# A change to a kernel

A Trainium2 kernel in raw Bass. Each change is traced through the code before it is run; then its result is given, and at the end why.

## The inputs

From the reference program:

~~~python
kernel_name = 'mk_gnn_resnorm_d4_gnn_r8_03eb74'
~~~

The reference program's inputs, by name, type and shape:

~~~text
x: float32 [1250, 1024]
src: int32 [21250]
dst: int32 [21250]
edge_type_8: int32 [21250]
L0_gnn_W: float32 [1024, 1024]
L0_gnn_b: float32 [1024]
L1_gnn_W_self0: float32 [1024, 1024]
L1_gnn_W_neigh0: float32 [1024, 1024]
L1_gnn_b0: float32 [1024]
L1_gnn_W_self1: float32 [1024, 1024]
L1_gnn_W_neigh1: float32 [1024, 1024]
L1_gnn_b1: float32 [1024]
L2_gnn_rms_w: float32 [1024]
L2_gnn_W_down: float32 [1024, 256]
L2_gnn_Wl: float32 [256, 256]
L2_gnn_Wr: float32 [256, 256]
L2_gnn_att: float32 [4, 64]
L2_gnn_W_up: float32 [256, 1024]
L3_gnn_weight: float32 [8, 1024, 1024]
L3_gnn_root: float32 [1024, 1024]
L3_gnn_bias: float32 [1024]
L3_gnn_w_gate: float32 [2048, 1024]
L3_gnn_b_gate: float32 [1024]
~~~

## The kernel

This version passes the check below. Parts that the changes do not touch are left out, as marked.

~~~python
from contextlib import ExitStack
import concourse.bass as bass
from concourse import mybir
F32 = mybir.dt.float32
F32R = mybir.dt.float32r
F16 = mybir.dt.float16
I32 = mybir.dt.int32
ALU = mybir.AluOpType
ACT = mybir.ActivationFunctionType
AX = mybir.AxisListType
N = 1250
D = 1024
NT = 10
EP = 128
ET = 167
E_LAST = 41
NREL = 8
ROWS = [128] * 9 + [98]
HW = [640, 610]
HC = [[(0, 384), (384, 256)], [(0, 384), (384, 226)]]
CH = [(0, 418), (418, 416), (834, 416)]
TPAD = 1280
RPAD = 10240
LN_EPS = 1e-5
RMS_EPS = 1e-6
NEG = -3.0e38
XS = 1024.0
KB = 1024
BASE = 16512
NX, NL, NZ, NB, NPT, NA, LAG = 4, 4, 10, 3, 11, 3, 5
NG, LAST_B = 3, (ET - 1) // NB
ORDER = ([0] * 9 + [0, 1] * 9 + [1, 2, 0] * ET)[:ET]
TURN_D = (8, 9, 2, 3, 4, 5, 6, 7, 0, 1)
HALVES = [(h, rel) for rel in range(NREL) for h in range(2)]
NBR = 4
NFR = 4
YS = 56.0
BH = 2 * NBR
NW = 8 * (16 - BH) + 16
UP_AT = {max(2 * r - 3, 0): r for r in range(1, NBR)}
NS, NU = 11, 4
SX2 = 248
HS = 1024 * YS
NMX = 16 * (NREL - NBR)
FOLD = [range(3 * n - 3, 3 * n) if 0 < n < 9 else range(24 + 40 * (n - 9) // 11, 24 + 40 * (n - 8) // 11) if n else range(0)
        for n in range(20)]
TALL = [NT] * BH
def behind(t):
    return min(max(int((t - 6) / (4.3 * NB)), 0), LAST_B)
SPLIT2 = [behind(17.3 * (n - 2) - 10) for n in range(16)]
SPLIT_WA = [behind(17.3 * (n + 1) - 10) for n in range(16)]
SPLIT_SLAB = [behind((215, 215, 232, 232, 250, 250, 250, 250, 267, 267, 267)[q] if q < NS else
                     270 + 5.5 * sum(TALL[:(q - NS) // 8]) + 2.75 * TALL[(q - NS) // 8]
                     + 0.343 * TALL[(q - NS) // 8] * ((q - NS) % 8 + 1)) for q in range(16 * NBR)]
SPLIT_X2 = [behind(SX2)] * 4 + [behind(SX2) + 1] * 4
PIECES = [list(range(b + min(max(b - 24, 0), NMX - LAST_B - 1), b + 1 + min(max(b - 23, 0), NMX - LAST_B - 1)))
          for b in range(LAST_B + 1)]
EARLY_MX = {0: ((1, 0),), 1: ((1, 1), (1, 2)), 3: ((2, 0),), 4: ((2, 1),), 5: ((2, 2),), 6: ((3, 0),), 7: ((3, 1),), 8: ((3, 2),)}
class Signal:
    counted = False
    def __init__(self, h, step=1):
        self.h, self.step, self.n, self.at, self.total = h, step, 0, {}, 0
    def tick(self, *key):
        self.n += self.step
        self.at[key] = self.n
        return self.h, self.step
    def __call__(self, *key):
        return self.h, self.at[key] if Signal.counted else self.at.get(key, 0)
    def now(self):
        return self.h, self.n
class Banks:
    def __init__(self, tiles, nothing):
        self.tiles, self.of, self.former, self.out = tiles, {}, {}, {None: (nothing, 0)}
        self.start()
    def start(self):
        self.turn, self.holds = 0, [None] * 8
    def take(self, *key, n=8, b=None):
# ... lines 78 to 84 left out
    def at(self, *key):
        return self.tiles[self.of.get(key, 0)]
# ... lines 87 to 93 left out
    def wait_ge(self, h, v):
        if v > self.seen.get(h, 0):
            self.seen[h] = v
            self.e.wait_ge(h, v)
# ... lines 98 to 103 left out
def dedupe_groups(t0, n):
    return [list(range(g, min(g + 4, t0 + n))) for g in range(t0, t0 + n, 4)]
DUP0, DUP1 = ([(ts, slice(t0, min(t0 + n, ET)) if ts[-1] == min(t0 + n, ET) - 1 else None)
               for t0 in range(0, ET, n) for ts in dedupe_groups(t0, min(n, ET - t0))] for n in (17, 34))
def program(nc, x, xt, src, dst, ety, w0, b0, ws0, wn0, bb0, ws1, wn1, bb1, rmsw, wdown, wl, wr, att, wup, wupt,
            wrel, wslab, root, bias, wgate, bgate, out):
    ctx = ExitStack()
    with ctx:
        def at(name, shape, dt, kb):
            return nc.alloc_sbuf_tensor_at(name, shape, dt, offset=BASE + int(kb * KB))
        def dram(name, shape, dt=F32):
            return nc.dram_tensor(name, shape, dt, kind="Internal").ap()
        T0 = [dram(f"T0_{i}", (TPAD, N)) for i in range(3)]
        TR = dram("TR", (RPAD, N))
        EM = dram("EM", (TPAD, N * 4))
# ... lines 119 to 128 left out
        UD = dram("UD", (NBR, N, D))
        VD = dram("VD", (NBR, 2, 128, D))
# ... lines 131 to 137 left out
        def landed(name):
            s = Signal(ctx.enter_context(nc.semaphore(name)), 16)
            signals.append(s)
            return s
        P, V, A, G = steps("tensor_done"), steps("vector_done"), steps("scalar_done"), steps("gpsimd_done")
        edges, t0_fill0, b_in = landed("edges"), landed("t0_fill0"), landed("b_in")
        paced = [landed(f"paced{i}") for i in range(2)]
        tr_fill, em_fill = [landed(f"tr_fill{i}") for i in range(2)], landed("em_fill")
        t0_add, tr_add = [landed(f"t0_add{i}") for i in range(3)], landed("tr_add")
        slab_in, bd_out = [landed(f"slab_in{i}") for i in range(5)], landed("bd_out")
        x_in, x1_out = [landed(f"x_in{i}") for i in range(NX)], [landed(f"x1_out{i}") for i in range(NX)]
        w_in, t_out = [landed(f"w_in{i}") for i in range(2)], [landed(f"t_out{i}") for i in range(5)]
        t_in, h_in = [landed(f"t_in{i}") for i in range(5)], [landed(f"h_in{i}") for i in range(NL)]
        z_in, x2_out = [landed(f"z_in{i}") for i in range(NZ)], [landed(f"x2_out{i}") for i in range(NZ)]
        rf_in, vf_out = [landed(f"rf_in{i}") for i in range(6)], [landed(f"vf_out{i}") for i in range(3)]
        up_in, up_out = landed("up_in"), landed("up_out")
        ww_in = [[landed(f"ww_in{layer}{i}") for i in range(2)] for layer in range(2)]
        wd_in, wlr_in, xl_out, ed_out = landed("wd_in"), landed("wlr_in"), landed("xl_out"), landed("ed_out")
        w2_in, wut_in = [landed(f"w2_in{i}") for i in range(3)], landed("wut_in")
        xw_out, ww_out = [landed(f"xw_out{i}") for i in range(3)], [landed(f"ww_out{i}") for i in range(2)]
# ... lines 158 to 164 stand in the diff
        sx_in = landed("sx_in")
        ws_in, gd_out, gd_in = [landed(f"ws_in{i}") for i in range(6)], landed("gd_out"), landed("gd_in")
        tr_in, w3_in = [landed(f"tr_in{i}") for i in range(NA)], [landed(f"w3_in{i}") for i in range(3)]
        xs_in, out_put = [landed(f"xs_in{i}") for i in range(3)], [landed(f"out_put{i}") for i in range(8)]
        psum = Banks([ctx.enter_context(nc.psum_tensor(f"ps{i}", [128, 512], F32)) for i in range(8)], P.h)
        ident = at("ident", [128, 128], F32, 0)
        lmask = at("lmask", [128, 128], F32, 0.5)
        zero_w = at("zero_w", [128, N], F32, 200.46875)
        bc = at("bc", [128, D], F32, 3)
        ei = at("ei", [EP, 3, ET], I32, 7)
        cnt = at("cnt", [EP, 2, ET], F32, 9)
        adr = at("adr", [EP, 2, ET], I32, 10.375)
        cg = at("cg", [EP, ET], F32, 9)
        dg = at("dg", [128, NT], F32, 17.96875)
        ef = at("ef", [EP, 3, ET], F32, 11.75)
        key = at("key", [EP, 2, ET], F32, 13.75)
        dup = at("dup", [EP, 2, ET], F32, 15.125)
# ... lines 182 to 184 left out
        onesf = at("onesf", [128, 2], F32, 17.59375)
# ... lines 186 to 193 left out
        t10 = at("t10", [128, 10], F32, 18.21875)
# ... lines 195 to 200 left out
        O = 19.5
# ... lines 202 to 244 left out
        atb = at("atb", [128, 256], F32, O + 171)
        zg = at("zg", [128, 9, 256], F32, O + 102.5)
        zg9 = at("zg9", [128, 1, 256], F32, 1)
        ed = at("ed", [128, NT, 4], F32, O + 187.5)
        wraw2 = [at(f"wraw2{i}", [128, 8, 128], F32, O + 172.25 + 4 * i) for i in range(3)]
        whl2 = [at(f"whl2{i}", [128, 2, 8, 128], F32R, O + 78.5 + 8 * i) for i in range(3)]
        wus = at("wus", [128, 2, 8, 256], F32R, O + 111.5)
        xw_t = [at(f"xw_t{i}", [128, 418], F32, 1 + 1.65625 * i) for i in range(3)]
        wa_t = at("wa_t", [128, 256], F32, 6)
        wb_t = [at(f"wb_t{i}", [128, 2, 2, 128], F32R, 11.75 + 2 * i) for i in range(2)]
        sw = [at(f"sw{i}", [128, 512], F32, O + 172.25 + 2 * ((i + 2) % 6)) for i in range(6)]
        sl = [at(f"sl{i}", [128, 2, 512], F16, kb) for i, kb in enumerate(
            [O + v for v in (103.5, 107.5, 160.25, 164.25, 86.5, 90.5, 94.5, 98.5, 78.5, 82.5)] + [11.75])]
        ue = [at(f"ue{i}", [128, 512], F32, kb) for i, kb in enumerate((1, 3, 5, O + 168.25))]
        wmx = at("wmx", [128, 16 * NBR], F32, 17)
        sx = at("sx", [128, 4, 128], F32, O + 148)
        wmx2 = at("wmx2", [128, NMX], F32, 16)
        isc = at("isc", [128, NREL], F32, 17)
        sbw = at("sbw", [128, 3, NBR], F32, 17.3125)
        xk = at("xk", [128, 8, N], F32, O + 39.25)
        x16 = at("x16", [128, 8, 2, N], F16, O)
        rsx = at("rsx", [128, NBR, NT], F32, 17.25)
        sc = at("sc", [128, NREL], F32, 17.40625)
        smx = at("smx", [128, NREL + 1], F32, 17.4375)
        gl = [at(f"gl{i}", [EP, NB, 256], F32, O + 129 + NB * i) for i in range(NG)]
        gr = [at(f"gr{i}", [EP, NB, 256], F32, O + 139 + NB * i) for i in range(NG)]
        ee = at("ee", [EP, ET, 4], F32, O + 184.5)
        eb = [at(f"eb{i}", [128, N, 4], F32, O + (0, 19.75, 90)[i]) for i in range(3)]
        m1 = at("m1", [128, 625, 4], F32, O + 110)
        m2 = at("m2", [128, 313, 4], F32, O + 119.875)
        m3 = at("m3", [128, 157, 4], F32, O + 124.875)
        pb = [at(f"pb{i}", [128, N], F32, O + 40 + 4.90625 * i) for i in range(6)]
        pt = [at(f"pt{i}", [128, 4, 128], F32, O + 128 + 2 * i) for i in range(NPT)]
        gn = at("gn", [128, NT, 256], F32, O + 160.25)
        gT = at("gT", [128, 2, N], F32, O + 80)
        wu = at("wu", [128, 2, D], F32, O + 180.25)
        mx = at("mx", [128, 3, 4], F32, O + 69.5)
        rd = at("rd", [128, 2, 4], F32, O + 69.5625)
        z3 = [at(f"z3{i}", [128, D], F32, O + 4 * i) for i in range(NT)]
        back, mid = (O + 40, O) if NBR % 2 == 0 else (O, O + 40)
        mh16 = at("mh16", [128, 8, 640], F16, mid)
        ml16 = at("ml16", [128, 8, 640], F16, mid + 20)
        whl16 = [at(f"whl16{i}", [128, 2, 8, 128], F16, O + (105, 113, 172.25)[i]) for i in range(3)]
        mh = at("mh", [128, 8, 640], F32R, mid)
        ml = at("ml", [128, 8, 640], F32R, mid + 20)
        xhb = at("xhb", [128, NT, D], F16, back)
        xob = at("xob", [128, NT, D], F16, back + 20)
        x3p = [[at(f"x3p{i}{t}", [128, D], F16, (13, 8.5, *(O + 4 * m for m in range(8)))[i] + 2 * t) for t in range(2)]
               for i in range(NT)]
        a16 = [at(f"a16{i}", [128, NT, 640], F16, O + 80 + 12.5 * i) for i in range(2)]
        acc = at("acc", [128, 8, N], F32, O + 121)
        wraw = [at(f"wraw{i}", [128, 8, 128], F32, O + 160.25 + 4 * i) for i in range(3)]
        whl = [at(f"whl{i}", [128, 2, 8, 128], F32R, O + (105, 113, 172.25)[i]) for i in range(3)]
        ar = [at(f"ar{i}", [128, 640], F32, 1 + 2.5 * i) for i in range(NA)]
# ... lines 299 to 312 left out
        on = [at(f"on{i}", [128, D], F32, O + 80 + 4 * i) for i in range(2)]
# ... lines 314 to 321 left out
        tiles3 = [wrel[rel, o] for h, rel in HALVES[BH:] for o in range(8)] + [wgate[0][o] for _ in range(2) for o in range(8)]
        TILES = [[[5 * h, 5 * h + 1, 5 * h + 2], [5 * h + 3, 5 * h + 4]] for h in range(2)]
        def groups_of(k0):
            return list(range(4 * k0, min(4 * k0 + 4, NT)))
        def four(ps, r):
            return ps[:, :].rearrange("p (m c) -> p m c", m=4)[:, :, 0:r]
        def tensor(pe):
# ... lines 329 to 378 left out
            sum_of(ps[:, 0:256], [(onesf[:, 0:1].broadcast_to([128, 128]), upt[:, k, :]) for k in range(8)]).then_inc(*P.tick("wmean"))
            more = iter(DUP1)
            for n in range(20):
# ... lines 382 to 384 left out
                for q in FOLD[n]:
# ... lines 386 to 453 left out
            for layer in range(2):
                for q in range(4):
# ... lines 456 to 469 left out
                    if layer == 0 and q == 0:
# ... lines 471 to 473 left out
                        pe.transpose(ps[0:NBR, 0:128], smx[:, 0:NBR], ident[:, :]).then_inc(*P.tick("bmx"))
                    if layer == 0 and q == 1:
# ... lines 476 to 478 left out
                        pe.matmul(ps[:, 0:NBR], smx[0:NBR, NREL:].broadcast_to([NBR, 128]), ident[0:NBR, 0:NBR], start=True,
# ... lines 480 to 538 left out
            for g in range(BH):
                tall = TALL[g]
                for m0 in (0, tall // 2):
                    for m in range(m0, m0 + tall // 2):
                        psum.take("u", g, m)
                    for k in range(8):
                        t = sl[(8 * g + k) % NS]
# ... lines 546 to 561 left out
            P.at["s8",] = P.n
            for g, (i, h) in enumerate(heads):
                r, s = ROWS[i], (4 * i + h) % 6
                w.wait_ge(*A("exp", i, h))
                for k0 in range(3):
                    ps = psum.take("pt", i, h, k0, n=6)
                    w.wait_ge(*psum.empty("pt", i, h, k0))
                    turn(ps, [(ps[0:ROWS[k], 128 * m:128 * m + r], pb[s][0:r, 128 * k:128 * k + ROWS[k]], ident[0:r, 0:r])
                              for m, k in enumerate(groups_of(k0))]).then_inc(*P.tick("pt", i, h, k0))
                def weighted_sum(g):
# ... lines 572 to 576 left out
                    w.wait_ge(*A("pt", i, h))
                    w.wait_ge(*V("pt", i, h))
                    sum_of(psum.at("att", i)[0:r, 65 * h:65 * h + 65],
                           [(pt[(3 * g + k // 4) % NPT][0:ROWS[k], k % 4, 0:r], xlx[0:ROWS[k], k, h, :])
# ... lines 581 to 640 left out
            def weigh(n, h, o, o0, cn, more=()):
                t, high, low = (whl16, mh16, ml16) if n < 16 else (whl, mh, ml)
                t, c = t[(8 * (n - BH) + o) % 3], slice(o0, o0 + cn)
                return [p for k in range(8) for p in ((t[:, 0, k, :], high[:, k, c]), (t[:, 0, k, :], low[:, k, c]),
                                                      (t[:, 1, k, :], high[:, k, c]))] + list(more)
            def weigh_sum(ps, n, h, o, c, cn, pairs):
                w.wait_ge(*V("w3", 8 * (n - BH) + o))
# ... lines 648 to 663 left out
            def count(n, h, av):
# ... lines 665 to 667 left out
                for c, (o0, cn) in enumerate(HC[h]):
                    ps = psum.take("cnt", n, c)
                    w.wait_ge(*psum.empty("cnt", n, c))
                    sum_of(ps[:, 0:cn], [(ones_h[:, :], asum[n // BH][:, 0, o0:o0 + cn])] if n > 0 else
                           [(ones_h[0:ROWS[k], :], av[0:ROWS[k], k, o0:o0 + cn]) for k in range(NT)]).then_inc(
                        *P.tick("cnt", n, c))
            for n, (h, rel) in enumerate(HALVES[0:BH]):
# ... lines 675 to 691 left out
                if n % 2 == 0 and rel + 1 < NBR:
                    build(rel + 1)
            w.wait_ge(*xd_in("x3"))
            for n, (h, rel) in enumerate(HALVES):
                if n < BH:
# ... lines 697 to 764 left out
        def vector(dve):
# ... lines 766 to 831 left out
            for n in range(20):
# ... lines 833 to 836 left out
                for q in FOLD[n]:
# ... lines 838 to 841 left out
            dve.tensor_copy(onesb[:, :], onesf[:, 0:1].broadcast_to([128, 128])).then_inc(*V.tick("onesb"))
            dve.memset(deg[:, :], 1.0).then_inc(*V.tick())
            w.wait_ge(*V.now())
            dve.tensor_reduce(out=smx[:, 0:NBR], in_=wmx[:, :].rearrange("p (r q) -> p r q", r=NBR), axis=AX.X,
                              op=ALU.max).then_inc(*V.tick("wmx"))
            for k in range(NT):
# ... lines 848 to 854 left out
                if k == 0:
                    w.wait_ge(*up_out("up"))
                    for f in vf_out:
                        w.wait_ge(*f("last"))
# ... lines 859 to 887 left out
            rsqrt(dve, w, dis[:, :], deg[:, :], t10[:, :], "dis")
# ... lines 889 to 1061 left out
            for s in x1_out:
                w.wait_ge(*s("last"))
            w.wait_ge(*bd_out("bd"))
            for layer in range(2):
# ... lines 1066 to 1070 left out
                for q in range(4):
# ... lines 1072 to 1088 left out
                    if layer == 0 and q == 0:
                        w.wait_ge(*P("bmx"))
                        dve.tensor_reduce(out=smx[0:NBR, NREL:], in_=psum.at("bmx")[0:NBR, 0:128], axis=AX.X, op=ALU.max).then_inc(
                            *psum.taken_out(V, "bmx"))
                        w.wait_ge(*V.now())
                        dve.tensor_scalar(out=smx[0:NBR, NREL:], in0=smx[0:NBR, NREL:], scalar1=1e-30, scalar2=1.0 / YS,
                                          op0=ALU.max, op1=ALU.mult).then_inc(*V.tick("bmx"))
                    if layer == 0 and q == 1:
                        w.wait_ge(*P("bsc"))
                        dve.tensor_copy(sbw[:, 1, :], psum.at("bsc")[:, 0:NBR]).then_inc(*psum.taken_out(V, "bsc"))
# ... lines 1099 to 1132 left out
            dve.tensor_tensor(t10[:, :], rsd[:, :], rsd[:, :], ALU.mult).then_inc(*V.tick())
            w.wait_ge(*V.now())
            dve.tensor_tensor(t10[:, :], t10[:, :], mvb[:, :, 1], ALU.mult).then_inc(*V.tick())
            w.wait_ge(*V.now())
            dve.tensor_scalar(out=vpe[:, :], in0=t10[:, :], scalar1=RMS_EPS, scalar2=None, op0=ALU.add).then_inc(*V.tick("rmsv"))
            w.wait_ge(*V.now())
            w.wait_ge(*em_fill("em"))
            for i in range(NT):
                turned_rows("x2T", i)
                if i == 5:
                    rsqrt(dve, w, rms[:, :], vpe[:, :], t10[:, :], "rms")
            w.wait_ge(*V.now())
            w.wait_ge(*P("x2T", 9, 1))
            for s in x2_out:
                w.wait_ge(*s("last"))
# ... lines 1148 to 1165 left out
            for s in (*t_out, *t_in):
                w.wait_ge(*s("last"))
# ... lines 1168 to 1193 left out
            for s in (*t_out, *t_in):
                w.wait_ge(*s("last"))
# ... lines 1196 to 1200 left out
                V.at["wb_t", n] = V.n
            def low_slab(q):
                t = sl[q % NS]
                w.wait_ge(*A("slab", q))
                dve.scalar_tensor_tensor(out=t[:, 1, :], in0=sw[q % 6][:, :], scalar=sbw[:, 0, q // 16:q // 16 + 1],
                                         in1=t[:, 0, :], op0=ALU.mult, op1=ALU.subtract).then_inc(*V.tick("slab", q))
            def whole_rows(k):
                w.wait_ge(*P("xw", 15, 2))
                dve.tensor_tensor(xk[:, k, :], xth[:, k, :].bitcast(F32), xtl[:, k, :].bitcast(F32), ALU.add).then_inc(
                    *V.tick("xk", k))
            def low_rows(k):
                w.wait_ge(*A("x16", k))
                dve.scalar_tensor_tensor(out=x16[:, k, 1, :], in0=xk[:, k, :], scalar=XS, in1=x16[:, k, 0, :],
                                         op0=ALU.mult, op1=ALU.subtract).then_inc(*V.tick("x16", k))
            def largest(j):
                w.wait_ge(*sx_in(j))
                dve.tensor_reduce(out=wmx2[:, j:j + 1], in_=sx[:, :, :], axis=AX.XY, op=ALU.max,
                                  apply_absolute_value=True).then_inc(*V.tick("wmx2", j))
            for b, t0 in enumerate(range(0, ET, NB)):
                a, m = b % NG, min(NB, ET - t0)
                for j in PIECES[b][:-1]:
                    largest(j)
                zl_, zr_, to = gl[a][:, 0:m, :], gr[a][:, 0:m, :], ee[:, t0:t0 + m, :].rearrange("p m h -> p (m h)")
                w.wait_ge(*rows_in[a](b))
                dve.tensor_tensor(zl_, zl_, zr_, ALU.add).then_inc(*V.tick())
                w.wait_ge(*V.now())
                dve.scalar_tensor_tensor(out=zr_.rearrange("p m f -> p (m f)"), in0=zl_.rearrange("p m f -> p (m f)"),
                                         scalar=0.2, in1=zl_.rearrange("p m f -> p (m f)"), op0=ALU.mult,
                                         op1=ALU.max).then_inc(*V.tick())
                w.wait_ge(*V.now())
                dve.tensor_tensor(zl_, zr_, atb[0:EP, None, :].broadcast_to([EP, m, 256]), ALU.mult).then_inc(*V.tick())
                w.wait_ge(*V.now())
                dve.tensor_reduce(out=to, in_=zl_.rearrange("p m (h d) -> p (m h) d", h=4), axis=AX.X,
                                  op=ALU.add).then_inc(*V.tick())
                w.wait_ge(*V.now())
                w.wait_ge(*A("cg"))
                dve.tensor_tensor(ee[:, t0:t0 + m, :], ee[:, t0:t0 + m, :], cg[:, t0:t0 + m, None].broadcast_to([EP, m, 4]),
                                  ALU.add).then_inc(*V.tick("ee", b))
                for n in range(16):
                    if SPLIT_WA[n] == b:
                        beside(n)
                    if SPLIT2[n] == b and n >= 3:
                        low2(n)
                for k in range(8):
                    if SPLIT_X2[k] == b:
                        whole_rows(k)
                        if k % 4 > 0:
                            low_rows(k - 1)
                        if k % 4 == 3:
                            low_rows(k)
                for q in range(16 * NBR):
                    if SPLIT_SLAB[q] == b:
                        low_slab(q)
                largest(PIECES[b][-1])
            w.wait_ge(*V.now())
            dve.tensor_reduce(out=smx[:, NBR:NREL], in_=wmx2[:, :].rearrange("p (r q) -> p r q", q=16), axis=AX.X,
                              op=ALU.max).then_inc(*V.tick("smx"))
            V.at["s8",] = V.n
            def maxima0(h):
                r = ROWS[0]
                w.wait_ge(*em_in[0](0))
                dve.tensor_reduce(out=mx[0:r, 0, h:h + 1], in_=eb[0][0:r, :, h], axis=AX.X, op=ALU.max,
                                  negate=True).then_inc(*V.tick("mx", 0, h))
            def maxima(i, part):
                if not 0 < i < NT:
                    return
                r, a = ROWS[i], i % 3
                w.wait_ge(*V.now())
                if part == 0:
                    w.wait_ge(*em_in[a](i))
                    dve.tensor_tensor(m1[0:r, :, :], eb[a][0:r, 0:625, :], eb[a][0:r, 625:1250, :], ALU.max).then_inc(*V.tick())
                elif part == 1:
                    dve.tensor_tensor(m2[0:r, :, :], m1[0:r, 0:313, :], m1[0:r, 312:625, :], ALU.max).then_inc(*V.tick())
                else:
# ... lines 1275 to 1296 left out
            for s in (xl_out, ed_out, *xw_out, *ww_out):
                w.wait_ge(*s("last"))
            for h in range(4):
                maxima0(h)
            for g, (i, h) in enumerate(heads):
                r = ROWS[i]
                if h < 3:
                    n = (3 * g + 1) % NPT
                    w.wait_ge(*P("pt", i, h, 1))
                    if 3 * g + 1 >= NPT:
                        w.wait_ge(*P("att", *heads[(3 * g + 1 - NPT) // 3]))
                    dve.tensor_copy(pt[n][:, :, 0:r], four(psum.at("pt", i, h, 1), r)).then_inc(
                        *psum.taken_out(V, "pt", i, h, 1))
                n = (3 * g + 2) % NPT
                ps = psum.at("pt", i, h, 2)
                w.wait_ge(*P("pt", i, h, 2))
                if 3 * g + 2 >= NPT:
                    w.wait_ge(*P("att", *heads[(3 * g + 2 - NPT) // 3]))
                dve.tensor_copy(pt[n][0:128, 0:1, 0:r], four(ps, r)[0:128, 0:1]).then_inc(*V.tick())
                t = psum.taken_out(V, "pt", i, h, 2)
                V.at["pt", i, h] = V.n
                dve.tensor_copy(pt[n][0:98, 1:2, 0:r], four(ps, r)[0:98, 1:2]).then_inc(*t)
# ... lines 1319 to 1329 left out
            for s in em_in:
                w.wait_ge(*s("last"))
# ... lines 1332 to 1367 left out
            for h in range(2):
                for o in range(8):
                    n = 8 * h + o
                    if h == 1 and o == 0:
# ... lines 1372 to 1374 left out
                        for r in range(NBR):
                            dve.tensor_scalar(out=rsx[:, r, :], in0=rsd[:, :], scalar1=sc[:, r:r + 1], scalar2=None,
                                              op0=ALU.mult).then_inc(*V.tick("rsx"))
# ... lines 1378 to 1387 left out
            def low3(s):
                w.wait_ge(*A("w3", s))
                if s < 8 * (16 - BH):
                    rel, t = HALVES[BH + s // 8][1], whl16[s % 3]
# ... lines 1392 to 1402 left out
            def build(r):
                def rest(i, j):
# ... lines 1405 to 1408 left out
                    dve.scalar_tensor_tensor(out=yy[r % 2][0:rk, i, j, 1, :], in0=ty[a][0:rk, :], scalar=rsx[0:rk, r, i:i + 1],
# ... lines 1410 to 1424 left out
            def places(n, rel, h):
                for c, (o0, cn) in enumerate(HC[h]):
                    w.wait_ge(*P("cnt", n, c))
                    w.wait_ge(*V.now())
                    dve.tensor_scalar(out=ib[:, o0:o0 + cn], in0=psum.at("cnt", n, c)[:, 0:cn], scalar1=1.0,
                                      scalar2=sc[:, rel:rel + 1] if n < BH else 1.0, op0=ALU.max, op1=ALU.mult).then_inc(
# ... lines 1431 to 1433 left out
            def sum_counts(n, part):
                if n == 16:
                    return
                u, av, to = HW[HALVES[n][0]], a16[n % 2], asum[n // BH]
# ... lines 1438 to 1453 left out
            def add_to_acc(n, rel, h, o):
                for c, (o0, cn) in enumerate(HC[h]):
# ... lines 1456 to 1460 left out
                    if n >= BH:
# ... lines 1462 to 1486 left out
            for n, (h, rel) in enumerate(HALVES[0:BH]):
                places(n, rel, h)
                for o in range(8):
# ... lines 1490 to 1494 left out
                    if o == 4 and n == BH - 1:
                        low3(0)
                        low3(1)
                if n % 2 == 0 and rel + 1 < NBR:
                    build(rel + 1)
            for n, (h, rel) in enumerate(HALVES):
                if n < BH:
# ... lines 1502 to 1514 left out
                for o in range(8):
                    s = 8 * (n - BH) + o
# ... lines 1517 to 1537 left out
            for h in range(2):
# ... lines 1539 to 1545 left out
                for o in range(8):
                    s = 8 * (16 + h - BH) + o
# ... lines 1548 to 1579 left out
        def scalar(act):
# ... lines 1581 to 1607 left out
            for q in range(16 * NFR):
# ... lines 1609 to 1612 left out
                if q + 5 < 16 * NFR:
# ... lines 1614 to 1616 left out
            put_fold(2 * NFR - 1)
            for f in vf_out:
                f.at["last",] = f.n
# ... lines 1620 to 1652 left out
            for s in x1_out:
                s.at["last",] = s.n
# ... lines 1655 to 1729 left out
            for s in x1_out:
                w.wait_ge(*s("last"))
# ... lines 1732 to 1766 left out
            for s in t_out:
                s.at["last",] = s.n
# ... lines 1769 to 1782 left out
            for s in x2_out:
                s.at["last",] = s.n
# ... lines 1785 to 1794 left out
            for i in range(NT):
# ... lines 1796 to 1799 left out
                act.dma_start(XR[128 * i:128 * i + r, :], xrn[0:r, i, :]).then_inc(*xl_out.tick("last"))
# ... lines 1801 to 1805 left out
            for i in range(NT):
                r, a0 = ROWS[i], 128 * i * (N + 1)
                w.wait_ge(*V("ed", i))
                act.dma_start(diag[a0:a0 + (r - 1) * (N + 1) + 1:N + 1, :], ed[0:r, i, :]).then_inc(*ed_out.tick("last"))
            w.wait_ge(*V("cg"))
            act.activation(cg[:, :], cg[:, :], ACT.Ln).then_inc(*A.tick("cg"))
            for s in t_out:
                w.wait_ge(*s("last"))
            def high_slab(q):
                if q < 2:
                    w.wait_ge(*V("ed", 9))
                elif q < 4:
                    w.wait_ge(*xl_out("last"))
                    w.wait_ge(*V("ed", 9))
                elif q < NS - 1:
                    w.wait_ge(*P("wat", 13 + (q - 4) // 2))
                elif q == NS - 1:
                    for s in ww_out:
                        w.wait_ge(*s("last"))
                else:
                    w.wait_ge(*P("slab", q - NS))
                w.wait_ge(*slab_w[q % 6](q))
                w.wait_ge(*V("sbw"))
                act.mul(sl[q % NS][:, 0, :], sw[q % 6][:, :], sbw[:, 0, q // 16:q // 16 + 1]).then_inc(*A.tick("slab", q))
            def put_u(g, m):
                n, r, j, rm = sum(TALL[:g]) + m, g // 2, g % 2, ROWS[m]
                a, c = n % NU, slice(512 * j, 512 * j + 512)
                to = UD[r, 128 * m:128 * m + rm, c]
                w.wait_ge(*P("u", g, m))
                if n >= NU:
                    w.wait_ge(*u_out[a](n - NU))
                t = psum.taken_out(A, "u", g, m)
                act.mul(ue[a][0:rm, :], psum.at("u", g, m)[0:rm, :], sbw[0:rm, 2, r:r + 1]).then_inc(*t)
                w.wait_ge(*A.now())
                act.dma_start(to, ue[a][0:rm, :]).then_inc(*u_out[a].tick(n))
# ... lines 1841 to 1843 left out
            for n in range(16):
# ... lines 1845 to 1862 left out
                    w.wait_ge(*ww_out[a](n - 2))
                copy(wb_t[a][:, 0, :, :], psum.at("wat", n)[:, 0:256].rearrange("p (g c) -> p g c", g=2), "wb_t", n)
                if n > 0:
                    put_ww(n - 1)
                if n == 13:
                    for q in range(4):
                        high_slab(q)
                if n == 14:
                    for q in range(4, 8):
                        high_slab(q)
            for k in range(8):
                w.wait_ge(*V("xk", k))
                act.mul(x16[:, k, 0, :], xk[:, k, :], XS).then_inc(*A.tick("x16", k))
            put_ww(15)
            for s in (*xw_out, *ww_out):
                s.at["last",] = s.n
            for q in range(8, NS):
                high_slab(q)
            for s in xw_out:
                w.wait_ge(*s("last"))
            for g in range(BH):
                for m in range(TALL[g] // 2):
                    put_u(g, m)
                for q in range(8 * g + NS, min(8 * g + 8 + NS, 8 * BH)):
                    high_slab(q)
                for m in range(TALL[g] // 2, TALL[g]):
                    put_u(g, m)
            for s in u_out:
                s.at["last",] = s.n
            act.activation(t10[:, 0:1], onesf[:, 0:1], ACT.Exp).then_inc(*A.tick())
            A.at["s8",] = A.n
            def exponentials(i, h):
                r, a, n = ROWS[i], i % 3, (4 * i + h) % 6
                w.wait_ge(*em_in[a](i))
                w.wait_ge(*V("mx", i, h))
                if 4 * i + h >= 6:
                    w.wait_ge(*P("pt", *heads[4 * i + h - 6], 2))
                if h == 3:
                    w.wait_ge(*G("apart", i, h))
                act.activation(pb[n][0:r, :], pb[n][0:r, :] if h == 3 else eb[a][0:r, :, h], ACT.Exp, bias=mx[0:r, a, h:h + 1]).then_inc(*A.tick("exp", i, h))
            w.wait_ge(*V("ee", LAST_B))
            for h in range(3):
                exponentials(0, h)
            for g, (i, h) in enumerate(heads):
                r = ROWS[i]
                for k0 in range(1 if h < 3 else 2):
                    n = (3 * g + k0) % NPT
                    w.wait_ge(*P("pt", i, h, k0))
                    if 3 * g + k0 >= NPT:
                        w.wait_ge(*P("att", *heads[(3 * g + k0 - NPT) // 3]))
                    t = psum.taken_out(A, "pt", i, h, k0)
                    A.at["pt", i, h] = A.n
                    act.activation(pt[n][:, :, 0:r], four(psum.at("pt", i, h, k0), r), ACT.Copy).then_inc(*t)
                if g + 3 < len(heads):
                    exponentials(*heads[g + 3])
                if h == 3 and i > 0:
                    w.wait_ge(*P("gT", i - 1))
                    t = psum.taken_out(A, "gT", i - 1)
                    act.activation(gT[:, :, 128 * i - 128:128 * i], psum.at("gT", i - 1)[:, 0:256].rearrange(
                        "p (k c) -> p k c", k=2), ACT.Copy).then_inc(*t)
            w.wait_ge(*P("gT", 9))
            t = psum.taken_out(A, "gT", 9)
            A.at["gT", 9] = A.n
# ... lines 1926 to 1969 left out
            def build(r):
                w.wait_ge(*V("rsx"))
                for i in range(NT):
                    rk = ROWS[i]
                    for j in range(2):
                        w.wait_ge(*V("yt", r, i, j))
                        act.mul(yy[r % 2][0:rk, i, j, 0, :], ty[j][0:rk, :], rsx[0:rk, r, i:i + 1]).then_inc(
                            *A.tick("yh", r, i, j))
            def high3(s):
                w.wait_ge(*w3_in[s % 3](s))
                if s < 3:
                    w.wait_ge(*P("y3", NBR - 1, 9, 1))
                else:
                    m, o = (s - 3) // 8 + BH, (s - 3) % 8
                    w.wait_ge(*(P("wm", m, o, 1) if m < 16 else P("zg", m - 16, o, 1)))
                if s < 8 * (16 - BH):
                    rel = HALVES[BH + s // 8][1]
# ... lines 1987 to 1996 left out
            for n in range(BH):
# ... lines 1998 to 2001 left out
                if n % 2 == 0 and n // 2 + 1 < NBR:
# ... lines 2003 to 2005 left out
            for n, (h, rel) in enumerate(HALVES):
                if n < BH:
# ... lines 2008 to 2012 left out
                for o in range(8):
                    high3(8 * (n - BH) + o + 2)
# ... lines 2015 to 2040 left out
            for h in range(2):
# ... lines 2042 to 2048 left out
                for o in range(8):
                    if 8 * (16 + h - BH) + o + 2 < NW:
                        high3(8 * (16 + h - BH) + o + 2)
# ... lines 2052 to 2064 left out
        def gpsimd(pool):
# ... lines 2066 to 2078 left out
            pool.memset(onesf[:, :], 1.0).then_inc(*G.tick("const"))
# ... lines 2080 to 2084 left out
            def add_counts(table, n, t, bound):
                flat = table.rearrange("a b -> (a b)").rearrange("(c d) -> c d", d=1)
                return pool.indirect_dma_start(
                    out=flat, out_offset=bass.IndirectOffsetOnAxis(ap=adr[:, n, t:t + 1], axis=0),
                    in_=cnt[:, n, t:t + 1], in_offset=None, bounds_check=bound, oob_is_err=True, compute_op=ALU.add)
            for t, n in enumerate(ORDER):
# ... lines 2091 to 2097 left out
                add_counts(T0[n], 0, t, TPAD * N - 1).then_inc(*t0_add[n].tick(t))
            for s in t0_add:
                s.at["last",] = s.n
            for f in tr_fill:
                w.wait_ge(*f("tr"))
            def times(t):
                w.wait_ge(*bd_out("bd"))
                pool.indirect_dma_start(
                    out=cg[:, t:t + 1], out_offset=None, in_=BD.rearrange("a b -> (a b)").rearrange("(c d) -> c d", d=1),
                    in_offset=bass.IndirectOffsetOnAxis(ap=adr[:, 0, t:t + 1], axis=0)).then_inc(*cg_in.tick("cg"))
            for t in range(ET):
                w.wait_ge(*tr_add.now())
                w.wait_ge(*V("adr", 1, min(t // 34 * 34 + 33, ET - 1)))
                add_counts(TR, 1, t, RPAD * N - 1).then_inc(*tr_add.tick("last"))
                for c in range(*(max(0, u - 20) + min(max(0, u - 60), 20) for u in (t, t + 1))):
                    if c < ET:
                        times(c)
# ... lines 2115 to 2124 stand in the diff
                if t // NB >= NG:
                    w.wait_ge(*V("ee", t // NB - NG))
                for to, table, row in ((gl, XL, 0), (gr, XR, 1)):
                    pool.indirect_dma_start(
                        out=to[a][:, m, :], out_offset=None, in_=table,
                        in_offset=bass.IndirectOffsetOnAxis(ap=ei[:, row, t:t + 1], axis=0)).then_inc(
                        *rows_in[a].tick(t // NB))
                if t >= LAG:
                    put_logits(t - LAG)
            for t in range(ET - LAG, ET):
                put_logits(t)
            for g, (i, h) in enumerate(heads):
                if h == 3:
                    r = ROWS[i]
                    w.wait_ge(*em_in[i % 3](i))
                    if g >= 6:
                        w.wait_ge(*P("pt", *heads[g - 6], 2))
                    pool.tensor_copy(pb[g % 6][0:r, :], eb[i % 3][0:r, :, h]).then_inc(*G.tick("apart", i, h))
# ... lines 2143 to 2182 left out
        def sync(sp):
# ... lines 2184 to 2198 left out
            fill(T0[0], zero_w, 0, TPAD).then_inc(*t0_fill0.tick("t0"))
# ... lines 2200 to 2215 left out
            for u in range(30):
                k, n = u // 3, u % 3
                w.wait_ge(*t0_add[n]("last"))
                if u >= 5:
                    w.wait_ge(*V("slab1" if (u - 5) % 3 == 1 else "slab02", (u - 5) // 3))
                elif u == 0:
                    w.wait_ge(*P("fold", 2 * NFR - 1, 1))
# ... lines 2223 to 2303 left out
            for s in x1_out:
                w.wait_ge(*s("last"))
# ... lines 2306 to 2334 left out
            for s in t_in:
                s.at["last",] = s.n
# ... lines 2337 to 2348 left out
                sp.dma_start(sw[q % 6][:, :], wslab[q // 8, q % 8]).then_inc(*slab_w[q % 6].tick(q))
            def load_piece(j):
                if j > 0:
                    w.wait_ge(*V("wmx2", j - 1))
                if j < NMX:
                    sp.dma_start(sx[:, :, :], wrel[NBR + j // 16, j // 2 % 8][:, 4 * (j % 2):4 * (j % 2) + 4, :]).then_inc(
                        *sx_in.tick(j))
            w.wait_ge(*P("x2T", 5, 1))
            w.wait_ge(*x2_out[5](5))
            load2(1)
            w.wait_ge(*P("x2T", 6, 1))
            w.wait_ge(*x2_out[6](6))
            load2(2)
            w.wait_ge(*P("xd", 2, 1))
            w.wait_ge(*up_out("up"))
            sp.dma_start(wus[:, :, :, :].bitcast(F32), UP).then_inc(*wut_in.tick("wus"))
            for n in range(3, 6):
                load2(n)
            load_piece(0)
            for b in range(LAST_B + 1):
                for j in PIECES[b][:-1]:
                    load_piece(j + 1)
                for n in range(6, 16):
                    if SPLIT2[n - 3] == b:
                        load2(n)
                if SPLIT2[15] == b:
                    for q in range(6):
                        load_slab(q)
                for q in range(6, 16 * NBR):
                    if SPLIT_SLAB[q - 6] == b:
                        load_slab(q)
                load_piece(PIECES[b][-1] + 1)
            def load_logits(i):
                r, a = ROWS[i], i % 3
                if i >= 3:
                    w.wait_ge(*A("exp", i - 3, 3))
                sp.dma_start(eb[a][0:r, :, :], EM[128 * i:128 * i + r, :].rearrange("p (s h) -> p s h", h=4)).then_inc(
                    *em_in[a].tick(i))
            w.wait_ge(*P("s8"))
            w.wait_ge(*V("s8"))
# ... lines 2389 to 2395 stand in the diff
            for i in range(3, NT):
                load_logits(i)
            for s in em_in:
                s.at["last",] = s.n
            def load_tr(n, k):
                (h, rel), u = HALVES[n], NT * n + k
                c, rk = HW[h], ROWS[k]
                if u >= NA:
                    w.wait_ge(*A("a16", (u - NA) // NT, (u - NA) % NT))
                sp.dma_start(ar[u % NA][0:rk, 0:c], TR[rel * N + 128 * k:rel * N + 128 * k + rk, 640 * h:640 * h + c]).then_inc(
                    *tr_in[u % NA].tick(u))
            def load3(s):
                if s < NW:
                    if s >= 3:
                        w.wait_ge(*V("w3", s - 3))
                    else:
                        w.wait_ge(*P("y3", NBR - 1, 9, 1))
                    sp.dma_start(wraw[s % 3][:, :, :], tiles3[s]).then_inc(*w3_in[s % 3].tick(s))
            w.wait_ge(*A("exp", 7, 3))
# ... lines 2415 to 2448 left out
            w.wait_ge(*tr_add("last"))
# ... lines 2450 to 2462 left out
            for n in range(BH):
                if n in UP_AT:
                    load_up(UP_AT[n])
                if n == BH - 3:
                    for q in range(3):
                        load3(q)
                if n % 2 == 0 and n > 0:
                    w.wait_ge(*P("agg", n - 1, 7, 1))
                    if n // 2 + 1 < NBR:
# ... lines 2472 to 2476 left out
            for n in range(BH, 16):
                for o in range(8):
                    load3(8 * (n - BH) + o + 3)
# ... lines 2480 to 2496 left out
            for h in range(2):
# ... lines 2498 to 2501 left out
                for o in range(8):
                    load3(8 * (16 + h - BH) + o + 3)
# ... lines 2504 to 2540 left out
def kernel(**inputs):
# ... lines 2542 to 2546 left out
    for name in _INS:
# ... lines 2548 to 2550 left out
        if name == "W_rel_s":
            a = a[:NBR].reshape(NBR, 8, 128, 2, 512).transpose(0, 3, 1, 2, 4).reshape(2 * NBR, 8, 128, 512)
# ... lines 2553 to 2562 left out
~~~

## The check

Each version is built for the chip and then run in the instruction-level simulator with its race detector on. The run must end, and the outputs must be finite and agree with the reference within bounds. A version can fail by a data race, a semaphore race, a deadlock, NaN or inf, wrong values, a read of memory that it has not written, or a refusal by the build. The simulator fills memory that was never written with NaN and refuses most reads of bytes that still belong to an earlier tile.

## Change 1, to the kernel above

~~~diff
--- before.py
+++ after.py
@@ -158,7 +158,7 @@
         slab_w, u_out = [landed(f"slab_w{i}") for i in range(6)], [landed(f"u_out{i}") for i in range(NU)]
         u_in, v_in, xd_out, xd_in = [landed(f"u_in{i}") for i in range(4)], landed("v_in"), landed("xd_out"), landed("xd_in")
         xd_first = [landed(f"xd_first{i}") for i in range(2)]
-        rows_in, em_put = [landed(f"rows_in{i}") for i in range(NG)], landed("em_put")
+        rows_in, em_put = [landed(f"rows_in{i}") for i in range(NG)], [landed(f"em_put{i}") for i in range(2)]
         dg_in = landed("dg_in")
         em_in, cg_in = [landed(f"em_in{i}") for i in range(3)], landed("cg_in")
         wu_in, x2_in, bg_in, acc_in = landed("wu_in"), landed("x2_in"), landed("bg_in"), landed("acc_in")
@@ -2115,10 +2115,10 @@
             def put_logits(t):
                 w.wait_ge(*V("ee", t // NB))
                 w.wait_ge(*ed_out("last"))
-                w.wait_ge(*em_put.now())
+                w.wait_ge(*em_put[t % 2].now())
                 pool.indirect_dma_start(
                     out=diag, out_offset=bass.IndirectOffsetOnAxis(ap=adr[:, 0, t:t + 1], axis=0),
-                    in_=ee[:, t, :], in_offset=None, bounds_check=TPAD * N - 1, oob_is_err=True).then_inc(*em_put.tick("last"))
+                    in_=ee[:, t, :], in_offset=None, bounds_check=TPAD * N - 1, oob_is_err=True).then_inc(*em_put[t % 2].tick("last"))
             w.wait_ge(*xl_out("last"))
             for t in range(ET):
                 a, m = (t // NB) % NG, t % NB
@@ -2389,7 +2389,8 @@
             w.wait_ge(*A("s8"))
             for s in (xl_out, ed_out, *xw_out, *ww_out, *u_out):
                 w.wait_ge(*s("last"))
-            w.wait_ge(*em_put("last"))
+            for s in em_put:
+                w.wait_ge(*s("last"))
             for i in range(3):
                 load_logits(i)
             sp.dma_start(wu[:, :, :], wup.rearrange("(k p) n -> p k n", p=128)).then_inc(*wu_in.tick("wu"))
~~~

### Trace

1. Hunks in order.
   - Hunk 1: `em_put` changes from one DMA signal to a list of two.
   - Hunk 2: `put_logits(t)` on gpsimd waits on and ticks `em_put[t % 2]`; the scatter from `ee[:, t, :]` into DRAM `diag` at offsets `adr[:, 0, t:t + 1]` is otherwise unchanged.
   - Hunk 3: sync waits for "last" on both signals before `load_logits(0..2)` reads `EM`.

2. Is the new object legal, and is there a semaphore left for it? Adding up the printed `landed(...)` lines gives about 150 with the engine signals, against the 256 on the core, of which some are reserved. Each list element is a `Signal` with step 16, and hunk 3 iterates the list. No tile or byte of SBUF moves. This closes on the count.

3. Semaphore values by hand.
   - t = 5 calls `put_logits(0)`: `em_put[0].now()` is 0, then the tick raises its target to 16.
   - t = 6 calls `put_logits(1)`: `em_put[1].now()` is 0, target 16.
   - `put_logits(2)` waits for `em_put[0]` at 16.
   - In the middle, `put_logits(80)` waits for `em_put[0]` at 640 (scatters 0, 2, ..., 78).
   - The final `put_logits(166)` waits for `em_put[0]` at 1328 and brings it to 1344; `em_put[1]` ends at 1328 after scatter 165.

   Each semaphore has at most one scatter in flight, so 16 more always means that one landed. Can two increments meet one wait? Not on either handle, since the same-parity predecessor is awaited first.

4. Does the reader still see everything? Sync waits for both "last" values, 1344 and 1328, before the first `load_logits`. All 167 scatters are covered by these two totals. Neither total needs a later load, and no cycle is added: the change only removes an edge between neighbouring scatters on gpsimd. A deadlock has no source here.

5. What ordered scatter t after scatter t-1 before? `w.wait_ge(*em_put.now())`, which held the issue until all earlier scatters had landed. Now scatter 1 is issued with only `V("ee", 0)`, `ed_out("last")` and an empty wait on `em_put[1]`. Do the remaining waits order it after scatter 0? `V("ee", 0)` is the logits batch for both t = 0 and 1 (NB = 3). `ed_out` covers the diagonal stores. The gathers wait on `V("ee", t // NB - NG)` only from t = 9 on, and the vector chain waits on `rows_in`. None of these depends on a scatter's completion. For scatter 80, scatter 79 on `em_put[1]` is likewise not awaited.

6. Does the shared Pool queue order them? The Trainium skill's DMA page states that two DMAs through one engine are not ordered, that nothing orders DMAs across the 16 engines, and that only the completion semaphore gives the order. Both scatters therefore can be in flight at once.

7. Do they touch the same memory? Both have `out=diag`, the same whole DRAM view, with runtime offsets bounded only by `TPAD * N - 1`. The rows come from `adr[:, 0, t]`, a cell per edge. The kernel's `dup`, `dedupe_groups` and the count gather into `cg` handle repeated edges, so one cell may be named by edges in neighbouring tiles. With 128 edges per tile and 1250 by 1250 cells, about 128 * 128 / 1562500 coincidences would be expected per neighbouring pair if endpoints were uniform and independent between tiles, or near 1.7 over 166 pairs. A detector taking the declared output range would see an overlap at scatters 0 and 1 already; one taking actual offsets probably finds a repeated pair. Lines that form `adr` and pad the last partition with its 41 edges are left out, so exact collisions cannot be listed.

8. Would values suffer? Repeated edges use the same `XL` and `XR` rows and the same counted cell, so both should write equal logits. The result would stay finite and probably right whichever lands last. The fault is an unordered pair of writes, not a numeric one.

9. Other neighbours: source slices `ee[:, t, :]` are distinct and only read by the scatters, and the diagonal stores remain ordered by `ed_out("last")`. Nothing further opens.

10. Weighing: counts, reader and capacity hold. What remains is the lost order between odd and even scatters into `diag`, an unordered write-write pair that the race detector should report first. The uncertainty is whether it compares actual rows and whether neighbouring tiles repeat an edge in this draw. The forecast is a data race.

Verdict before the run: it fails with a data race (chance of passing: 17 in 100).

### Result

The version failed with a data race.

~~~text
RaceCondition: Single-core race (core 0)
WRITE(EM) without proper synchronization with prior op WRITE(EM) that updates em_put0 to 64, but this WRITE only waited on em_put0 >= 48. Both are SDMA packets (numbered per (queue, engine) ring, over the whole run, in the order their producers registered them): prior is packet #531 on SWDGE queue 0 (qPoolDynamic) engine 5; current is packet #534 on SWDGE queue 0 (qPoolDynamic) engine 5: same ring (engine 5), but no packet from #531 up to (not including) #534 carries DMB or WB, and a bit on the later packet itself orders nothing before it. Remedy: DMB or WB on the earlier packet (or one betwee [cut]
Prior Instruction I-38373 :  PL DMACopy out=[dt.float32@EM_set:[[4, 1600000], [1, 4]]] in=[dt.float32@ee_216_set+24:[[668, 128], [1, 4]], dt.int32@adr_55_set+6:[[334, 128], [1, 1]], R[Pool_val_1599999_38371]] queue=qPoolDynamic mode=Copy oob_is_err=True cce_op=AluOpType.bypass single_packet=False ant_dge_precooked=False  update:S[em_put0]+=16
Current Instruction I-38383 :  PL DMACopy out=[dt.float32@EM_set:[[4, 1600000], [1, 4]]] in=[dt.float32@ee_216_set+28:[[668, 128], [1, 4]], dt.int32@adr_55_set+7:[[334, 128], [1, 1]], R[Pool_val_1599999_38381]] queue=qPoolDynamic mode=Copy oob_is_err=True cce_op=AluOpType.bypass single_packet=False ant_dge_precooked=False  update:S[em_put1]+=16
~~~

## Why change 1 failed

Another version passed the same check. Against the failing version (the hunks that bear on the fault; 9 others are left out):

~~~diff
--- before.py
+++ after.py
@@ -158,7 +157,7 @@
         slab_w, u_out = [landed(f"slab_w{i}") for i in range(6)], [landed(f"u_out{i}") for i in range(NU)]
         u_in, v_in, xd_out, xd_in = [landed(f"u_in{i}") for i in range(4)], landed("v_in"), landed("xd_out"), landed("xd_in")
         xd_first = [landed(f"xd_first{i}") for i in range(2)]
-        rows_in, em_put = [landed(f"rows_in{i}") for i in range(NG)], [landed(f"em_put{i}") for i in range(2)]
+        rows_in, em_put = [landed(f"rows_in{i}") for i in range(NG)], landed("em_put")
         dg_in = landed("dg_in")
         em_in, cg_in = [landed(f"em_in{i}") for i in range(3)], landed("cg_in")
         wu_in, x2_in, bg_in, acc_in = landed("wu_in"), landed("x2_in"), landed("bg_in"), landed("acc_in")
@@ -2115,10 +2115,10 @@
             def put_logits(t):
                 w.wait_ge(*V("ee", t // NB))
                 w.wait_ge(*ed_out("last"))
-                w.wait_ge(*em_put[t % 2].now())
+                w.wait_ge(*em_put.now())
                 pool.indirect_dma_start(
                     out=diag, out_offset=bass.IndirectOffsetOnAxis(ap=adr[:, 0, t:t + 1], axis=0),
-                    in_=ee[:, t, :], in_offset=None, bounds_check=TPAD * N - 1, oob_is_err=True).then_inc(*em_put[t % 2].tick("last"))
+                    in_=ee[:, t, :], in_offset=None, bounds_check=TPAD * N - 1, oob_is_err=True).then_inc(*em_put.tick("last"))
             w.wait_ge(*xl_out("last"))
             for t in range(ET):
                 a, m = (t // NB) % NG, t % NB
@@ -2377,21 +2375,23 @@
                 for q in range(6, 16 * NBR):
                     if SPLIT_SLAB[q - 6] == b:
                         load_slab(q)
-                load_piece(PIECES[b][-1] + 1)
+                for j in PIECES[b]:
+                    load_piece(j + 1)
             def load_logits(i):
                 r, a = ROWS[i], i % 3
                 if i >= 3:
                     w.wait_ge(*A("exp", i - 3, 3))
                 sp.dma_start(eb[a][0:r, :, :], EM[128 * i:128 * i + r, :].rearrange("p (s h) -> p s h", h=4)).then_inc(
                     *em_in[a].tick(i))
+            w.wait_ge(*V("ee", LAST_B))
+            w.wait_ge(*em_put("last"))
+            load_logits(0)
             w.wait_ge(*P("s8"))
             w.wait_ge(*V("s8"))
             w.wait_ge(*A("s8"))
             for s in (xl_out, ed_out, *xw_out, *ww_out, *u_out):
                 w.wait_ge(*s("last"))
-            for s in em_put:
-                w.wait_ge(*s("last"))
-            for i in range(3):
+            for i in range(1, 3):
                 load_logits(i)
             sp.dma_start(wu[:, :, :], wup.rearrange("(k p) n -> p k n", p=128)).then_inc(*wu_in.tick("wu"))
             for i in range(3, NT):
~~~

The pair is two scatters into `EM`. The prior one reads `ee_216_set+24` and `adr_55_set+6` and brings `em_put0` to 64. That is t = 6, the fourth even scatter (0, 2, 4, 6). The current one reads +28 and +7, so it is t = 7.

`w.wait_ge(*em_put[t % 2].now())` makes `put_logits(7)` wait for `em_put1`, which covers scatters 1, 3 and 5. The last wait on `em_put0` on the Pool queue is the one in `put_logits(6)`, for 48, which covers 0, 2 and 4. Scatter 6 is therefore not awaited before scatter 7 is issued (only `put_logits(8)` waits for 64), as the message says ("only waited on em_put0 >= 48").

The message adds that sharing a ring does not help without a barrier bit. The Trainium skill's DMA page agrees: only the completion semaphore orders two DMAs.

The repair restores one `em_put` with `w.wait_ge(*em_put.now())`, which holds scatter 7 until scatter 6 has landed. This cures the missing order. The sync queue's `w.wait_ge(*em_put("last"))` then again names one total.

A chip would likely give the same numbers. A cell repeated between tiles gets logits from the same `XL` and `XR` rows and the same count, so either order leaves the same value. The lines that form `adr` are left out, and no chip run exists (not run).

The trace in hindsight. The forecast was right. Step 5 decided it, by finding that no remaining wait covers the neighbouring scatter, and step 6 closed off queue order as a defence. The counts hold: 640 before scatter 80, 1344 and 1328 at the end. Step 7 left open whether the checker takes the declared range or actual rows. It named scatters 6 and 7 and individual packets, not 0 and 1, which makes actual addresses likely. Steps 7 and 8 leaned on the left-out `adr` lines. That step 8's values agree was not run.

To carry over. When one completion semaphore for a chain of indirect scatters into the same DRAM tensor is split by parity, check that each scatter still waits for the one just before it, because the shared Pool queue does not order their writes.
